# A change to a kernel

A Trainium2 kernel in Tile for eight cores. Each change is traced through the code before it is run; then its result is given, and at the end why.

## The inputs

From the reference program:

~~~python
kernel_name = 'mk_xattn_ffn_d1_seqx_r2_0ffeea'
~~~

The reference program's inputs, by name, type and shape, before any split over the cores:

~~~text
x: bfloat16 [4, 1024, 512]
ctx_1024: bfloat16 [4, 1024, 512]
L0_xattn_Wq: bfloat16 [512, 512]
L0_xattn_Wk: bfloat16 [512, 512]
L0_xattn_Wv: bfloat16 [512, 512]
L0_xattn_bv: bfloat16 [512]
L0_xattn_Wo: bfloat16 [512, 512]
L0_xattn_bo: bfloat16 [512]
L0_ffn_controller: bfloat16 [512, 32, 4]
L0_ffn_f1: bfloat16 [512, 32, 4, 32]
L0_ffn_bias: bfloat16 [32, 4, 32]
L0_ffn_f2: bfloat16 [32, 4, 32, 512]
~~~

## The kernel

This version passes the check below.

~~~python
from collections import deque
import numpy as np
import ml_dtypes
import concourse.bass as bass
from concourse import mybir
from concourse.kernels.custom_comms.operand import get_peer_info
from concourse.libnrt import PhysicalAddress
from concourse.replica_groups import logical_to_physical_core_id
FP32 = mybir.dt.float32
BF16 = mybir.dt.bfloat16
ACT = mybir.ActivationFunctionType
ALU = mybir.AluOpType
AX = mybir.AxisListType
ENG = mybir.EngineType
SCALE = float(1.0 / np.sqrt(32.0))
EPS = 1e-5
DEN_MIN = 1e-15
DEN_MAX = 1e15
GROUPS = [list(range(8))]
C_BM = 0
C_REP = C_BM + 128
C_GM = C_REP + 1024
C_IND = C_GM + 256
C_ONE = C_IND + 1024
C_TIE = C_ONE + 128
C_BD = C_TIE + 256
C_E0 = C_BD
C_END = C_E0 + 128
def input_shard_spec():
    pair = ("core_a", "core_b")
    return {
        "x": (pair, None, None),
        "ctx_1024": (pair, None, None),
        "L0_xattn_Wk": ("hbm", None),
        "L0_xattn_Wv": ("hbm", None),
        "L0_xattn_bv": ("hbm",),
    }
def _const_table():
    c = np.zeros((128, C_END), np.float32)
    p = np.arange(128)[:, None]
    r = np.arange(128)[None]
    c[:, C_BM:C_REP] = (p // 32) == (r % 32) // 8
    for q in range(8):
        c[:, C_REP + 128 * q : C_REP + 128 * (q + 1)] = p == 16 * q + 4 * (r // 32) + (r % 32) // 8
    t = np.arange(256)[None]
    c[:, C_GM:C_IND] = (p % 8) == (t // 32)
    cc = np.arange(512)[None]
    for b in range(2):
        c[:, C_IND + 512 * b : C_IND + 512 * (b + 1)] = p == 16 * b + cc // 32
    c[:, C_ONE:C_TIE] = 1.0
    c[0, C_TIE:C_BD] = np.tile(np.linspace(0.0, 1e-6, 32, dtype=np.float32), 8)
    c[0, C_E0:C_END] = 1.0
    return c.astype(ml_dtypes.bfloat16)
def _mask_table():
    m = np.zeros((2, 128, 2, 2, 64), np.float32)
    c = np.arange(64)
    for h in range(2):
        s = 64 * (c // 32) + 32 * h + c % 32
        m[h] = (np.arange(128)[:, None] < s[None])[:, None, None]
        m[h, 0, 1, 0, 0] = 1.0
    return m.reshape(256, 256).astype(ml_dtypes.bfloat16)
def _causal_table():
    p = np.arange(128)
    t = np.arange(1024)
    m = np.zeros((2, 128, 4, 1024), np.float32)
    for h in range(2):
        for T in range(4):
            row = 256 * T + 64 * (p // 32) + 32 * h + p % 32
            m[h, :, T] = np.where(t[None] < row[:, None], 0.0, -1e30)
    m[0, 0, 0, 0] = 0.0
    return m.reshape(256, 4096).astype(ml_dtypes.bfloat16)
def kernel(tc, ins, outs):
    nc = tc.nc
    x, ctx, out = ins["x"], ins["ctx_1024"], outs[0]
    h = nc.sync.partition_id() % 2
    consts = nc.inline_tensor(_const_table(), name="own_consts")
    eye = nc.inline_tensor(np.eye(128).astype(ml_dtypes.bfloat16), name="own_eye")
    bounce = nc.dram_tensor("own_bounce", [128, 8, 512], BF16)
    causal = nc.inline_tensor(_causal_table(), name="own_causal")
    masks = nc.inline_tensor(_mask_table(), name="own_masks")
    with (
        tc.sbuf_pool(name="w", bufs=1) as wp,
        tc.sbuf_pool(name="work", bufs=2) as kp,
        tc.psum_pool(name="ps", bufs=1) as pp,
    ):
        clock = {"t": 0.0, "mm": 0}
        def mm_tile(dt=FP32):
            clock["mm"] += 1
            return pp.tile([128, 512], dt, name="mm", tag="mm", bufs=3)
        ident = wp.tile([128, 128], BF16, name="ident")
        cst = wp.tile([128, C_END], BF16, name="cst")
        msk = wp.tile([128, 2, 2, 64], BF16, name="msk")
        x_sb = wp.tile([128, 4, 512], BF16, name="x_sb")
        every = [wp.tile([128, 8, 512], BF16, name="every%d" % u) for u in range(2)]
        wkT = wp.tile([128, 4, 256], BF16, name="wkT")
        wvT = wp.tile([128, 4, 256], BF16, name="wvT")
        wqT = wp.tile([128, 4, 512], BF16, name="wqT")
        woT = wp.tile([128, 4, 512], BF16, name="woT")
        ctxT = wp.tile([128, 4, 1024], BF16, name="ctxT", tag="C")
        xv = x[0].rearrange("(T j two r) d -> j two r T d", T=4, j=4, two=2, r=32)
        wq = ins["L0_xattn_Wq"]
        wo = ins["L0_xattn_Wo"]
        bv = wp.tile([128, 256], BF16, name="bv")
        bo = wp.tile([128, 512], BF16, name="bo")
        ctl = wp.tile([128, 4, 128], BF16, name="ctl")
        bia = wp.tile([128, 128], BF16, name="bia")
        hs = nc.scalar.partition_id() % 2
        for j in range(3):
            nc.scalar.dma_start(out=x_sb[32 * j : 32 * j + 32], in_=xv[j, bass.ds(hs, 1)].rearrange("o r T d -> (o r) T d"))
        nc.sync.dma_start_transpose(out=ctxT[:, :, 0:512], in_=ctx[0, 0:512, :])
        nc.sync.dma_start_transpose(out=wkT[:], in_=ins["L0_xattn_Wk"][:, :])
        nc.sync.dma_start_transpose(out=wqT[:, :, 0:256], in_=wq[bass.ds(h * 256, 256), :])
        nc.sync.dma_start_transpose(out=wvT[:], in_=ins["L0_xattn_Wv"][:, :])
        nc.sync.dma_start_transpose(out=ctxT[:, :, 512:1024], in_=ctx[0, 512:1024, :])
        nc.sync.dma_start_transpose(out=wqT[:, :, 256:512], in_=wq[bass.ds((1 - h) * 256, 256), :])
        nc.sync.dma_start_transpose(out=woT[:, 0:2], in_=wo[:, bass.ds(h * 256, 256)])
        nc.sync.dma_start_transpose(out=woT[:, 2:4], in_=wo[:, bass.ds((1 - h) * 256, 256)])
        nc.scalar.preload_act_table_set("natural_log_exp_and_others")
        f1 = wp.tile([128, 4, 4096], BF16, name="f1")
        f2 = wp.tile([128, 32, 512], BF16, name="f2")
        f1v = ins["L0_ffn_f1"].rearrange("(k p) e s f -> p k (e s f)", p=128)
        f2v = ins["L0_ffn_f2"].rearrange("e s f d -> (s f) e d")
        eps_t = wp.tile([128, 1], FP32, name="eps_t")
        nc.vector.memset(eps_t[:], EPS)
        xn = wp.tile([128, 4, 512], BF16, name="xn", tag="D")
        xnT = wp.tile([128, 4, 512], BF16, name="xnT", tag="E")
        QT = wp.tile([128, 4, 512], BF16, name="QT")
        KTs = [wp.tile([128, 2, 2, 512], BF16, name="KT%d" % i) for i in range(2)]
        Vs = [wp.tile([128, 8, 8, 33], BF16, name="V%d" % i) for i in range(2)]
        attnT = wp.tile([128, 4, 512], BF16, name="attnT")
        x1 = wp.tile([128, 4, 512], FP32, name="x1")
        xb = wp.tile([128, 2, 512], FP32, name="xb")
        recs = wp.tile([128, 2, 4, 2, 4], FP32, name="recs")
        x2 = wp.tile([128, 4, 512], BF16, name="x2", tag="D")
        x2T = wp.tile([128, 4, 512], BF16, name="x2T", tag="E")
        yout = wp.tile([128, 4, 512], BF16, name="yout")
        state = {"evac": 0}
        def evac(out_ap, in_ap, eng=None):
            if eng is None:
                state["evac"] += 1
                eng = "v" if state["evac"] % 2 else "s"
            if eng == "v":
                nc.vector.tensor_copy(out=out_ap, in_=in_ap)
            else:
                nc.scalar.copy(out=out_ap, in_=in_ap)
        def transpose8(dst, c0, srcs, eng=None):
            n = len(srcs)
            clock["mm"] += 1
            ps = pp.tile([128, 1024], BF16, name="mm", tag="mm", bufs=3)
            for i, src in enumerate(srcs):
                for k in range(4):
                    nc.tensor.transpose(ps[:, 512 * i + 128 * k : 512 * i + 128 * k + 128], src[:, 128 * k : 128 * k + 128], ident[:])
            evac(
                dst[:, :, c0 : c0 + 128 * n].rearrange("p k (i c) -> p i k c", i=n),
                ps[:, 0 : 512 * n].rearrange("p (i k c) -> p i k c", i=n, k=4), eng,
            )
        def ln_stats(src, Ts):
            n = len(Ts)
            mv = kp.tile([128, n, 2], FP32, name="mv%d" % n)
            for i, T in enumerate(Ts):
                st = kp.tile([128, 6], FP32, name="st", bufs=4)
                nc.vector.bn_stats(out=st[:], in_=src[:, T])
                nc.vector.bn_aggr(out=mv[:, i], in_=st[:])
            rs = kp.tile([128, n], FP32, name="rs%d" % n)
            nc.scalar.activation(out=rs[:], in_=mv[:, :, 1], func=ACT.Ln, bias=eps_t[:])
            nc.scalar.activation(out=rs[:], in_=rs[:], func=ACT.Exp, scale=-0.5)
            return mv, rs
        def ln_apply(dst, src, Ts, mv, rs):
            for i, T in enumerate(Ts):
                nc.vector.tensor_scalar(
                    out=dst[:, T], in0=src[:, T], scalar1=mv[:, i, 0:1], scalar2=rs[:, i : i + 1],
                    op0=ALU.subtract, op1=ALU.mult,
                )
        def blocks(src2d):
            return [src2d[:, 128 * k : 128 * k + 128] for k in range(4)]
        def q_proj(m, half, eng="v"):
            ps = mm_tile()
            c = slice(256 * half, 256 * half + 256)
            for k in range(4):
                nc.tensor.matmul(ps[:, 0:256], lhsT=wqT[:, k, 128 * m : 128 * m + 128], rhs=xnT[:, k, c], start=k == 0, stop=k == 3)
            evac(QT[:, m, c], ps[:, 0:256], eng)
            yield 0.55, 0.0, False
        def k_proj(m, c, eng=None):
            ps = mm_tile()
            for k in range(4):
                nc.tensor.matmul(
                    ps[:], lhsT=wkT[:, k, 128 * m : 128 * m + 128], rhs=ctxT[:, k, 512 * c : 512 * c + 512],
                    start=k == 0, stop=k == 3,
                )
                if k == 1:
                    yield 0.55, 0.0, True
            evac(KTs[0][:, c, m], ps[:], eng)
            yield 0.55, 0.0, False
        def v_proj(t2):
            ps = mm_tile()
            for u in range(2):
                t = 2 * t2 + u
                for k in range(4):
                    nc.tensor.matmul(
                        ps[:, 256 * u : 256 * u + 256], lhsT=ctxT[:, k, 128 * t : 128 * t + 128], rhs=wvT[:, k],
                        start=k == 0 and u == 0, stop=k == 3, skip_group_check=True,
                    )
                if u == 0:
                    yield 0.6, 0.0, True
            nc.vector.tensor_tensor(
                out=Vs[0][:, 2 * t2 : 2 * t2 + 2, :, 0:32],
                in0=ps[:].rearrange("p (u a c) -> p u a c", u=2, a=8),
                in1=bv[:].rearrange("p (a c) -> p a c", a=8).unsqueeze(1).broadcast_to([128, 2, 8, 32]), op=ALU.add,
            )
            yield 0.6, 0.0, False
        def unit_qk(m, half, tp):
            base = 256 * half
            off = max(0, 128 * tp - base)
            KT = KTs[m // 2]
            s = [pp.tile([128, 2, 2, 256], FP32, name="s", tag="s", bufs=2) for _ in range(2)]
            for u in range(2):
                for hd in range(4):
                    r = 32 * hd
                    t = 2 * tp + u
                    nc.tensor.matmul(
                        s[hd // 2][:, hd % 2, u, off:256],
                        lhsT=KT[r : r + 32, t // 4, m % 2, 128 * (t % 4) : 128 * (t % 4) + 128],
                        rhs=QT[r : r + 32, m, base + off : base + 256],
                        start=True, stop=True, tile_position=(r, 0),
                    )
            return s
        def unit_exp(m, half, tp, hp, s, pt):
            off = max(0, 128 * tp - 256 * half)
            hs = slice(2 * hp, 2 * hp + 2)
            nc.scalar.activation(out=pt[:, hs, :, off:256], in_=s[:, :, :, off:256], func=ACT.Exp, scale=SCALE)
        def unit_mask(m, half, tp, pt):
            off = 128 * tp - 256 * half
            if off < 0:
                return
            nc.gpsimd.memset(pt[:, :, 1, off : off + 64], 0.0)
            for u in range(2):
                c = off + 64 * u
                nc.gpsimd.tensor_tensor(
                    out=pt[:, :, u, c : c + 64], in0=pt[:, :, u, c : c + 64],
                    in1=msk[:, 1 if tp == 0 else 0, u].unsqueeze(1).broadcast_to([128, 4, 64]), op=ALU.mult,
                )
        def unit_pv(m, half, tp, pt, pv):
            off = max(0, 128 * tp - 256 * half)
            V = Vs[m // 2]
            nt = 2 * half + 2
            for u in range(2):
                t = 2 * tp + u
                for sb in range(off // 128, 2):
                    for a in range(4):
                        nc.tensor.matmul(
                            pv[:, sb, a], lhsT=pt[:, a, u, 128 * sb : 128 * sb + 128], rhs=V[:, t, 4 * (m % 2) + a, :],
                            start=(t == 0 and sb == 0 and a == 0), stop=(u == 1 and tp == min(nt - 1, 2 * half + sb)), skip_group_check=True,
                        )
        def unit_norm(m, half, pv):
            rec = recs[:, half, m]
            nc.vector.reciprocal(out=rec, in_=pv[:, :, :, 32])
            at = kp.tile([128, 2, 128], BF16, name="at")
            nc.vector.tensor_tensor(
                out=at[:].rearrange("p b (a c) -> p b a c", a=4), in0=pv[:, :, :, 0:32],
                in1=rec.unsqueeze(3).broadcast_to([128, 2, 4, 32]), op=ALU.mult,
            )
            return at
        def unit_out(m, half, at):
            ps = mm_tile(BF16)
            for sb in range(2):
                nc.tensor.transpose(ps[:, 128 * sb : 128 * sb + 128], at[:, sb], ident[:])
            evac(attnT[:, m, 256 * half : 256 * half + 256], ps[:, 0:256], "v")
        class Stream:
            def __init__(self, gen):
                self.gen, self.ready, self.hold, self.done = gen, 0.0, None, False
            def step(self):
                before = clock["mm"]
                r = next(self.gen, None)
                if r is None:
                    self.done = True
                    self.hold = None
                    return
                clock["t"] = max(clock["t"], self.ready) + r[0]
                self.ready = clock["t"] + r[1]
                if not r[2]:
                    self.hold = None
                elif self.hold is None:
                    self.hold = before
        def settle(streams, n, but=None):
            for st in streams:
                while st is not but and st.hold is not None and clock["mm"] + n - st.hold > 3:
                    st.step()
        def run_filler(streams, until, heat=False):
            while clock["t"] < until:
                for st in streams:
                    if not st.done and st.ready <= clock["t"] + 0.05:
                        settle(streams, 2, st)
                        st.step()
                        break
                else:
                    if heat:
                        settle(streams, 1)
                        ps = mm_tile()
                        while clock["t"] < until:
                            nc.tensor.matmul(ps[:], lhsT=warm[:, 0:128], rhs=warm[:], start=True, stop=True)
                            clock["t"] += 0.27
                    return
        def attention(units, dues, streams, after):
            pend = deque()
            pv = {}
            late = deque()
            act = 0.0
            def flush():
                m, half, tp, pt = pend.popleft()
                if tp == 0:
                    pv[m, half] = pp.tile([128, 2, 4, 33], FP32, name="pv", tag="pv", bufs=1)
                unit_pv(m, half, tp, pt, pv[m, half])
                clock["t"] += 0.3
                if tp == 2 * half + 1:
                    late.append((m, half, unit_norm(m, half, pv.pop((m, half)))))
                    after(m, half)
            for i, (m, half, tp) in enumerate(units):
                while dues and dues[0][0] <= i:
                    st = dues.popleft()[1]
                    while not st.done:
                        settle(streams, 1, st)
                        st.step()
                pt = kp.tile([128, 4, 2, 256], BF16, name="pt", bufs=3)
                s = unit_qk(m, half, tp)
                for hp in range(2):
                    unit_exp(m, half, tp, hp, s[hp], pt)
                unit_mask(m, half, tp, pt)
                full = 128 * tp - 256 * half <= 0
                clock["t"] = max(clock["t"], act) + 0.4
                act = clock["t"] + (2.05 if full else 1.2)
                if late:
                    settle(streams, 1)
                    unit_out(*late.popleft())
                    clock["t"] += 0.2
                if len(pend) > 1:
                    flush()
                pend.append((m, half, tp, pt))
                print(i, clock, act, len(dues))
                run_filler([st for _, st in dues] + streams, act - 0.3, True)
            while pend or late:
                out = late.popleft() if late else None
                if pend:
                    flush()
                if out:
                    settle(streams, 1)
                    unit_out(*out)
                run_filler(streams, clock["t"] + 0.5)
        flags = wp.tile([128, 8, 16], BF16, name="flags")
        def share_range_check():
            ends = kp.tile([128, 4], FP32, name="ends", bufs=1)
            flat = recs[:].rearrange("p h m b a -> p (h m b a)")
            nc.vector.tensor_reduce(out=ends[:, 0:1], in_=flat, axis=AX.X, op=ALU.min)
            nc.vector.tensor_reduce(out=ends[:, 1:2], in_=flat, axis=AX.X, op=ALU.max)
            nc.vector.tensor_scalar(out=ends[:, 2:3], in0=ends[:, 0:1], scalar1=1.0 / DEN_MAX, scalar2=None, op0=ALU.is_ge)
            nc.vector.tensor_scalar(out=ends[:, 3:4], in0=ends[:, 1:2], scalar1=1.0 / DEN_MIN, scalar2=None, op0=ALU.is_le)
            good = wp.tile([128, 16], BF16, name="good")
            nc.vector.tensor_tensor(
                out=good[:], in0=ends[:, 2:3].broadcast_to([128, 16]), in1=ends[:, 3:4].broadcast_to([128, 16]), op=ALU.mult,
            )
            with tc.collective(replica_groups=GROUPS, shared_outs=[flags[:]], sems=1) as cc:
                cc.remote_dma_broadcast_einops(flags[:], good[:], remote_sem=cc.sems[0], repeat="R p f -> S p R f")
                cc.wait_inc(cc.sems[0], 16, acquire=[flags[:]])
        def rows_in_range():
            worst = kp.tile([128, 1], BF16, name="worst", bufs=1)
            nc.vector.tensor_reduce(out=worst[:], in_=flags[:].rearrange("p r f -> p (r f)"), axis=AX.X, op=ALU.min)
            ps = mm_tile()
            nc.tensor.matmul(ps[:, 0:1], lhsT=cst[:, C_ONE : C_ONE + 128], rhs=worst[:], start=True, stop=True)
            count = kp.tile([128, 1], mybir.dt.int32, name="count", bufs=1)
            nc.vector.tensor_copy(out=count[:], in_=ps[:, 0:1])
            return count
        def attention_with_max():
            with tc.For_i(0, 4, 1) as T:
                rows = bass.ds(T * 128, 128)
                hide = kp.tile([128, 1024], BF16, name="hide", tag="inner", bufs=1)
                nc.sync.dma_start(out=hide[:], in_=causal[bass.ds(h * 128, 128), bass.ds(T * 1024, 1024)])
                qs = kp.tile([128, 4, 128], BF16, name="qs", tag="perm")
                nc.vector.tensor_copy(out=qs[:], in_=QT[:, :, rows])
                for m in range(4):
                    at = kp.tile([128, 128], BF16, name="at")
                    for a in range(4):
                        rr = 32 * a
                        ps = pp.tile([128, 1024], FP32, name="s", tag="s", bufs=2)
                        for c in range(2):
                            nc.tensor.matmul(
                                ps[:, 512 * c : 512 * c + 512], lhsT=qs[rr : rr + 32, m],
                                rhs=KTs[m // 2][rr : rr + 32, c, m % 2],
                                start=True, stop=True, tile_position=(rr, 0),
                            )
                        sc = kp.tile([128, 1024], FP32, name="sc", tag="pt", bufs=3)
                        nc.vector.tensor_tensor(out=sc[:], in0=ps[:], in1=hide[:], op=ALU.add)
                        col = kp.tile([128, 4], FP32, name="col")
                        nc.vector.tensor_reduce(out=col[:, 0:1], in_=sc[:], axis=AX.X, op=ALU.max)
                        nc.vector.tensor_scalar(out=col[:, 1:2], in0=col[:, 0:1], scalar1=-SCALE, scalar2=None, op0=ALU.mult)
                        pr = kp.tile([128, 1024], BF16, name="pr", tag="pt", bufs=3)
                        nc.scalar.activation(out=pr[:], in_=sc[:], func=ACT.Exp, scale=SCALE, bias=col[:, 1:2])
                        nc.vector.tensor_reduce(out=col[:, 2:3], in_=pr[:], axis=AX.X, op=ALU.add)
                        nc.vector.reciprocal(out=col[:, 3:4], in_=col[:, 2:3])
                        pst = pp.tile([128, 1024], BF16, name="mm", tag="mm", bufs=3)
                        for k in range(8):
                            nc.tensor.transpose(pst[:, 128 * k : 128 * k + 128], pr[:, 128 * k : 128 * k + 128], ident[:])
                        prT = kp.tile([128, 1024], BF16, name="prT", tag="pt", bufs=3)
                        nc.vector.tensor_copy(out=prT[:], in_=pst[:])
                        po = pp.tile([128, 32], FP32, name="pv", tag="pv", bufs=1)
                        for k in range(8):
                            nc.tensor.matmul(
                                po[:], lhsT=prT[:, 128 * k : 128 * k + 128], rhs=Vs[m // 2][:, k, 4 * (m % 2) + a, 0:32],
                                start=k == 0, stop=k == 7,
                            )
                        nc.vector.tensor_scalar(out=at[:, rr : rr + 32], in0=po[:], scalar1=col[:, 3:4], scalar2=None, op0=ALU.mult)
                    ps = mm_tile(BF16)
                    nc.tensor.transpose(ps[:, 0:128], at[:], ident[:])
                    nc.vector.tensor_copy(out=attnT[:, m, rows], in_=ps[:, 0:128])
        def ffn_steps(half):
            T0, c0 = 2 * half, 256 * half
            Ts = (T0, T0 + 1)
            engs = ("s", "v") if half else ("v", "v")
            for T in Ts:
                ps = mm_tile()
                if half:
                    nc.tensor.matmul(ps[:], lhsT=ident[:], rhs=x_sb[:, T], start=True, stop=False)
                    nc.tensor.matmul(ps[:], lhsT=cst[:, C_E0:C_END], rhs=bo[:], start=False, stop=False)
                for k in range(4):
                    nc.tensor.matmul(ps[:], lhsT=attnT[:, k, 128 * T : 128 * T + 128], rhs=woT[:, k], start=k == 0 and not half, stop=k == 3)
                    if k == 1:
                        yield 0.6, 0.0, True
                st = kp.tile([128, 6], FP32, name="st", bufs=4)
                if half:
                    nc.vector.bn_stats(out=st[:], in_=ps[:])
                    nc.scalar.copy(out=x1[:, T], in_=ps[:])
                else:
                    nc.vector.tensor_tensor(out=x1[:, T], in0=ps[:], in1=xb[:, T], op=ALU.add)
                    nc.vector.bn_stats(out=st[:], in_=x1[:, T])
                mv = kp.tile([128, 2], FP32, name="mv1")
                nc.vector.bn_aggr(out=mv[:], in_=st[:])
                rs = kp.tile([128, 1], FP32, name="rs1")
                nc.scalar.activation(out=rs[:], in_=mv[:, 1:2], func=ACT.Ln, bias=eps_t[:])
                nc.scalar.activation(out=rs[:], in_=rs[:], func=ACT.Exp, scale=-0.5)
                nc.vector.tensor_scalar(
                    out=x2[:, T], in0=x1[:, T], scalar1=mv[:, 0:1], scalar2=rs[:], op0=ALU.subtract, op1=ALU.mult,
                )
                yield 0.6, (0.0 if T == T0 else 1.2 if half else 4.0), False
            perm = kp.tile([128, 256], BF16, name="perm")
            permT = kp.tile([128, 2, 128], BF16, name="permT", bufs=1)
            def choose(i, n):
                w = 128 * n
                lg = mm_tile()
                for k in range(4):
                    nc.tensor.matmul(
                        lg[:, 0:w], lhsT=ctl[:, k], rhs=x2T[:, k, c0 + 128 * i : c0 + 128 * i + w], start=k == 0, stop=False,
                    )
                nc.tensor.matmul(lg[:, 0:w], lhsT=cst[:, C_ONE : C_ONE + 128], rhs=cst[:, C_TIE : C_TIE + w], start=False, stop=True)
                gmax = kp.tile([128, 8], FP32, name="gmax")
                lgv = lg[:, 0:w].rearrange("p (g t) -> p g t", t=32)
                nc.vector.tensor_reduce(out=gmax[:, 0 : 4 * n], in_=lgv, axis=AX.X, op=ALU.max)
                nc.vector.tensor_tensor(
                    out=perm[:, 128 * i : 128 * i + w].rearrange("p (g t) -> p g t", t=32), in0=lgv,
                    in1=gmax[:, 0 : 4 * n].unsqueeze(2).broadcast_to([128, 4 * n, 32]), op=ALU.is_equal,
                )
            def turn(i, n):
                ps = mm_tile(BF16)
                for u in range(n):
                    nc.tensor.transpose(ps[:, 128 * u : 128 * u + 128], perm[:, 128 * (i + u) : 128 * (i + u) + 128], ident[:])
                nc.vector.tensor_copy(out=permT[:, i : i + n], in_=ps[:, 0 : 128 * n].rearrange("p (u c) -> p u c", u=n))
            if half:
                transpose8(x2T, 128 * T0, [x2[:, T0]], "s")
                yield 0.35, 0.7, False
                choose(0, 1)
                yield 0.6, 0.3, False
                transpose8(x2T, 128 * T0 + 128, [x2[:, T0 + 1]], "s")
                yield 0.35, 0.7, False
                turn(0, 1)
                choose(1, 1)
                yield 0.7, 0.2, False
            else:
                transpose8(x2T, 128 * T0, [x2[:, T] for T in Ts], "v")
                yield 0.6, 1.0, False
                choose(0, 2)
                yield 0.9, 1.8, False
                turn(0, 2)
                yield 0.2, 0.7, False
            pm = wp.tile([128, 8, 256], BF16, name="pm") if half else None
            def combine_matrix(q2):
                ps = mm_tile()
                for v in range(2):
                    q = 2 * q2 + v
                    nc.tensor.matmul(
                        ps[:, 256 * v : 256 * v + 256], lhsT=cst[:, C_REP + 128 * q : C_REP + 128 * q + 128], rhs=perm[:],
                        start=True, stop=True,
                    )
                nc.vector.tensor_tensor(
                    out=pm[:, 2 * q2 : 2 * q2 + 2], in0=ps[:].rearrange("p (v c) -> p v c", v=2),
                    in1=cst[:, C_GM : C_GM + 256].unsqueeze(1).broadcast_to([128, 2, 256]), op=ALU.mult,
                )
            disp = wp.tile([128, 8, 4, 128], BF16, name="disp", tag="C")
            for g in range(0, 8, 2):
                if half:
                    if g == 4:
                        turn(1, 1)
                        combine_matrix(0)
                        combine_matrix(1)
                    big = pp.tile([128, 2, 512], FP32, name="s", tag="s", bufs=2)
                    pss = [big[:, 0], big[:, 1]]
                else:
                    pss = [mm_tile()[:], mm_tile()[:]]
                for k in range(4):
                    for a in range(2):
                        r = 32 * ((g + a) % 4)
                        nc.tensor.matmul(
                            pss[a][:, 128 * k : 128 * k + 128], lhsT=x2[r : r + 32, T0 + g // 4, 128 * k : 128 * k + 128],
                            rhs=permT[r : r + 32, g // 4], start=True, stop=True, tile_position=(r, 0),
                        )
                if half:
                    evac(disp[:, g : g + 2].rearrange("p a k c -> p a (k c)"), big[:], "v" if g == 2 else "s")
                    if g > 2:
                        combine_matrix(g // 2)
                else:
                    for a in range(2):
                        evac(disp[:, g + a].rearrange("p k c -> p (k c)"), pss[a], "v")
                yield 0.5, (0.3 if half else 1.0), False
            inner = kp.tile([128, 32, 32], BF16, name="inner", bufs=1)
            for b in range(2):
                ps = mm_tile()
                for e in range(16):
                    for k in range(4):
                        ee = 16 * b + e
                        nc.tensor.matmul(
                            ps[:, 32 * e : 32 * e + 32], lhsT=f1[:, k, 128 * ee : 128 * ee + 128],
                            rhs=disp[:, :, k, 4 * ee : 4 * ee + 4].rearrange("p g s -> p s g"), start=(e == 0 and k == 0), stop=False, skip_group_check=True,
                        )
                    if e % 4 == 3 and (half == 0 or e == 7):
                        yield 0.35, 0.0, True
                nc.tensor.matmul(ps[:], lhsT=bia[:], rhs=cst[:, C_IND + 512 * b : C_IND + 512 * b + 512], start=False, stop=True, skip_group_check=True)
                nc.vector.scalar_tensor_tensor(
                    out=inner[:, 16 * b : 16 * b + 16].rearrange("p (a e) c -> p a (e c)", a=4),
                    in0=ps[:].rearrange("p (a c) -> p a c", a=4), scalar=0.0,
                    in1=cst[:, C_BM:C_REP].unsqueeze(1).broadcast_to([128, 4, 128]), op0=ALU.max, op1=ALU.mult,
                )
                yield 0.35, (1.3 if b else 0.0), False
            inter = wp.tile([128, 8, 512], BF16, name="inter")
            for q in range(0, 8, 2):
                if half:
                    big = pp.tile([128, 2, 512], FP32, name="s", tag="s", bufs=2)
                    pss = [big[:, 0], big[:, 1]]
                else:
                    pss = [mm_tile()[:], mm_tile()[:]]
                for v in range(2):
                    for a in range(4):
                        e = 4 * (q + v) + a
                        nc.tensor.matmul(
                            pss[v][32 * a : 32 * a + 32], lhsT=inner[:, e], rhs=f2[:, e], start=True, stop=True, tile_position=(0, 32 * a),
                        )
                if half:
                    evac(inter[:, q : q + 2], big[:], "sv"[q // 2 % 2])
                else:
                    for v in range(2):
                        evac(inter[:, q + v], pss[v], "vs"[v])
                    if q % 4:
                        nc.sync.dma_start(
                            out=bounce[:].rearrange("(q c) g d -> (c g) q d", q=8)[:, q - 2 : q + 2], in_=inter[:, q - 2 : q + 2],
                        )
                yield 0.8, 0.5, False
            if not half:
                sets = wp.tile([128, 8, 512], BF16, name="sets")
                for i in range(2):
                    nc.sync.dma_start(out=sets[64 * i : 64 * i + 64], in_=bounce[64 * i : 64 * i + 64])
                yield 0.0, 5.0, False
            for u in range(2):
                ps = mm_tile()
                if half:
                    for q in range(8):
                        nc.tensor.matmul(ps[:], lhsT=pm[:, q, 128 * u : 128 * u + 128], rhs=inter[:, q], start=q == 0, stop=q == 7)
                else:
                    for j in range(4):
                        nc.tensor.matmul(
                            ps[32 * j : 32 * j + 32], lhsT=perm[:, 128 * u + 32 * j : 128 * u + 32 * j + 32], rhs=sets[:, 4 * u + j],
                            start=True, stop=True, tile_position=(0, 32 * j),
                        )
                nc.vector.tensor_tensor(out=yout[:, T0 + u], in0=ps[:], in1=x1[:, T0 + u], op=ALU.add)
                yield 0.5, 0.0, False
        def route(arm, r):
            phys = logical_to_physical_core_id(arm.logical - arm.logical % 8 + r, arm.node_id_4)
            return get_peer_info(arm.pa, PhysicalAddress.from_phys(phys, node_id=arm.node_id_4))
        def pair_exchange(part):
            K = [t[:, part] for t in KTs]
            V = [t[:, 4 * part : 4 * part + 4] for t in Vs]
            with tc.collective(replica_groups=GROUPS, shared_outs=[K[1], V[1]], sems=2, alternate_barrier_sems=True) as cc:
                for arm in tc.SwitchCoreId([ENG.Pool], n=256):
                    to = route(arm, arm.logical % 8 ^ 1)
                    kw = dict(pid=to.peer_pid, routing_id=to.peer_routing_id, dma_engine_mask=to.peer_dma_mask)
                    cc.remote_dma(K[1], K[0], remote_sem=cc.sems[0], **kw)
                    cc.remote_dma(V[1], V[0], remote_sem=cc.sems[1], **kw)
                for k in (2 * part, 2 * part + 1):
                    nc.gpsimd.memset(f1[0:1, k, 0:1], 0.0)
                    nc.sync.dma_start(out=f1[:, k], in_=f1v[:, k])
                for k in range(4 * part):
                    nc.gpsimd.memset(f2[0:1, 8 * k, 0:1], 0.0)
                    nc.sync.dma_start(out=f2[:, 8 * k : 8 * k + 8], in_=f2v[:, 8 * k : 8 * k + 8])
                cc.wait_inc(cc.sems[0], 16, acquire=[K[1]])
                cc.wait_inc(cc.sems[1], 16, acquire=[V[1]])
        ov = out.rearrange("b (T j two r) d -> T j r b two d", T=4, j=4, two=2, r=32)
        def gather(half, clear=False):
            with tc.collective(replica_groups=GROUPS, shared_outs=[e[:] for e in every], sems=2, alternate_barrier_sems=True) as cc:
                for u in range(2):
                    src = yout[:, 2 * half + u]
                    for arm in tc.SwitchCoreId([ENG.Pool], n=256):
                        me = arm.logical % 8
                        if me:
                            to = route(arm, 0)
                            cc.remote_dma(
                                every[u][:, me], src, remote_sem=cc.sems[u],
                                pid=to.peer_pid, routing_id=to.peer_routing_id, dma_engine_mask=to.peer_dma_mask,
                            )
                            if clear:
                                nc.gpsimd.memset(every[u][:], 0.0)
                            continue
                        cc.wait_entry_barrier(synchronizes=[every[u][:]])
                        total = 0
                        for r in range(1, 8):
                            phys = logical_to_physical_core_id(arm.logical + r, arm.node_id_4)
                            frm = PhysicalAddress.from_phys(phys, node_id=arm.node_id_4)
                            total += bin(get_peer_info(frm, arm.pa).peer_dma_mask).count("1")
                        nc.gpsimd.tensor_copy(out=every[u][:, 0], in_=src)
                        cc.wait_inc(cc.sems[u], total, acquire=[every[u][:]])
                    for j in range(4):
                        for w in range(2):
                            (nc.scalar if half and w else nc.sync).dma_start(
                                out=ov[2 * half + u, j, :, :, w],
                                in_=every[u][32 * j : 32 * j + 32].rearrange("p (b two) d -> p b two d", two=2)[:, :, w],
                            )
        with tc.manual_schedule(engines={ENG.PE, ENG.Pool}):
            hp = nc.gpsimd.partition_id() % 2
            nc.gpsimd.dma_start(out=x_sb[96:128], in_=xv[3, bass.ds(hp, 1)].rearrange("o r T d -> (o r) T d"))
            nc.gpsimd.dma_start(out=ident[:], in_=eye[:, :])
            nc.gpsimd.dma_start(out=bo[:], in_=ins["L0_xattn_bo"][:].unsqueeze(0).broadcast_to([128, 512]))
            nc.gpsimd.dma_start(out=bv[:], in_=ins["L0_xattn_bv"][:].unsqueeze(0).broadcast_to([128, 256]))
            nc.gpsimd.dma_start(out=msk[:], in_=masks[bass.ds(hp * 128, 128)].rearrange("p (i a c) -> p i a c", i=2, a=2))
            nc.gpsimd.memset(bia[:], 0.0)
            nc.gpsimd.memset(Vs[0][:, :, :, 32:33], 1.0)
            warm = wp.tile([128, 512], BF16, name="warm")
            nc.vector.memset(warm[:], 0.0)
            ps = mm_tile()
            for _ in range(9):
                nc.tensor.matmul(ps[:], lhsT=warm[:, 0:128], rhs=warm[:], start=True, stop=True)
            def xn_t(T, eng=None):
                transpose8(xnT, 128 * T, [xn[:, T], xn[:, T + 1]], eng)
            def ln(T):
                mv, rs = ln_stats(x_sb, (T, T + 1))
                ln_apply(xn, x_sb, (T, T + 1), mv, rs)
            ln(0)
            for T in range(2):
                nc.gpsimd.tensor_tensor(out=xb[:, T], in0=x_sb[:, T], in1=bo[:], op=ALU.add)
            nc.gpsimd.dma_start(out=cst[:], in_=consts[:, :])
            nc.gpsimd.dma_start(out=ctl[:], in_=ins["L0_ffn_controller"].rearrange("(k p) e s -> p k (e s)", p=128))
            nc.gpsimd.dma_start(out=bia[0:32], in_=ins["L0_ffn_bias"].rearrange("e s f -> e (s f)"))
            def now(gen):
                for _ in gen:
                    pass
            def piece(cost, f, *a):
                f(*a)
                yield cost, 0.0, False
            now(k_proj(0, 0, "s"))
            now(k_proj(1, 0, "s"))
            xn_t(0, "v")
            now(v_proj(0))
            now(q_proj(0, 0, "s"))
            now(v_proj(1))
            dues = deque()
            for due, gen in (
                (1, piece(0.0, pair_exchange, 0)),
                (2, q_proj(1, 0, "v")),
                (4, q_proj(2, 0, "v")),
                (5, piece(0.0, ln, 2)),
                (6, q_proj(3, 0, "v")),
                (8, piece(0.6, xn_t, 2, "v")),
                (8, q_proj(0, 1, "v")),
                (10, k_proj(0, 1, "v")),
                (11, k_proj(1, 1, "v")),
                (12, v_proj(2)),
                (12, v_proj(3)),
                (12, piece(0.0, pair_exchange, 1)),
                (12, q_proj(1, 1, "v")),
                (16, q_proj(2, 1, "v")),
                (20, q_proj(3, 1, "v")),
            ):
                dues.append((due, Stream(gen)))
            units = [(m, 0, tp) for m in range(4) for tp in range(2)] + [(m, 1, tp) for m in range(4) for tp in range(4)]
            small = Stream(ffn_steps(0))
            small.ready = 1e9
            def after(m, half):
                if (m, half) == (3, 0):
                    print("SMALL", clock)
                    small.ready = clock["t"] + 2.0
            attention(units, dues, [small], after)
            big = Stream(ffn_steps(1))
            print("ATT", clock)
            sent, count = False, None
            n = 0
            while not big.done:
                if small.done or big.ready <= clock["t"] + 0.05 and small.ready > clock["t"] + 0.05:
                    settle([small], 2)
                    big.step()
                    n += 1
                elif small.ready <= clock["t"] + 0.05:
                    settle([big], 2)
                    small.step()
                else:
                    clock["t"] = min(big.ready, small.ready)
                if n >= 6 and small.done and not sent:
                    sent = True
                    share_range_check()
                    gather(0, clear=True)
                if n >= 16 and sent and count is None:
                    count = rows_in_range()
            print("END", clock, n, small.done, sent)
            assert sent and count is not None
            gather(1)
            safe = nc.values_load(count[0:1, 0:1], min_val=0, max_val=128)
            with tc.If(safe < 128, preferred_fallthrough_block=False):
                attention_with_max()
                for half in range(2):
                    for _ in ffn_steps(half):
                        pass
                    gather(half)
~~~

## The check

Each version is built for the chip and then run in the instruction-level simulator with its race detector on. The run must end, and the outputs must be finite and agree with the reference within bounds. A version can fail by a data race, a semaphore race, a deadlock, NaN or inf, wrong values, a read of memory that it has not written, or a refusal by the build. The simulator fills memory that was never written with NaN and refuses most reads of bytes that still belong to an earlier tile. Tile gives a tile its slot at its first write; tiles of one tag take their slots in the order in which the code first writes them, while other ready work may be reordered; a deadlock over slots is found when the kernel is built.

## Change 1, to the kernel above

~~~diff
--- before.py
+++ after.py
@@ -23,9 +23,8 @@
 C_IND = C_GM + 256
 C_ONE = C_IND + 1024
 C_TIE = C_ONE + 128
-C_BD = C_TIE + 256
-C_E0 = C_BD
-C_END = C_E0 + 128
+C_BD = C_TIE + 128
+C_END = C_BD
 def input_shard_spec():
     pair = ("core_a", "core_b")
     return {
@@ -48,8 +47,7 @@
     for b in range(2):
         c[:, C_IND + 512 * b : C_IND + 512 * (b + 1)] = p == 16 * b + cc // 32
     c[:, C_ONE:C_TIE] = 1.0
-    c[0, C_TIE:C_BD] = np.tile(np.linspace(0.0, 1e-6, 32, dtype=np.float32), 8)
-    c[0, C_E0:C_END] = 1.0
+    c[0, C_TIE:C_BD] = np.tile(np.linspace(0.0, 1e-6, 32, dtype=np.float32), 4)
     return c.astype(ml_dtypes.bfloat16)
 def _mask_table():
     m = np.zeros((2, 128, 2, 2, 64), np.float32)
@@ -91,7 +89,7 @@
         cst = wp.tile([128, C_END], BF16, name="cst")
         msk = wp.tile([128, 2, 2, 64], BF16, name="msk")
         x_sb = wp.tile([128, 4, 512], BF16, name="x_sb")
-        every = [wp.tile([128, 8, 512], BF16, name="every%d" % u) for u in range(2)]
+        every = [wp.tile([128, 8, 512], BF16, name="every%d" % u) for u in range(3)]
         wkT = wp.tile([128, 4, 256], BF16, name="wkT")
         wvT = wp.tile([128, 4, 256], BF16, name="wvT")
         wqT = wp.tile([128, 4, 512], BF16, name="wqT")
@@ -285,6 +283,12 @@
             for st in streams:
                 while st is not but and st.hold is not None and clock["mm"] + n - st.hold > 3:
                     st.step()
+        def heater(until, streams):
+            settle(streams, 1)
+            ps = mm_tile()
+            while clock["t"] < until:
+                nc.tensor.matmul(ps[:], lhsT=wkT[:, 0, 0:128], rhs=wkT[:, 0:2], start=True, stop=True)
+                clock["t"] += 0.27
         def run_filler(streams, until, heat=False):
             while clock["t"] < until:
                 for st in streams:
@@ -294,11 +298,7 @@
                         break
                 else:
                     if heat:
-                        settle(streams, 1)
-                        ps = mm_tile()
-                        while clock["t"] < until:
-                            nc.tensor.matmul(ps[:], lhsT=warm[:, 0:128], rhs=warm[:], start=True, stop=True)
-                            clock["t"] += 0.27
+                        heater(until, streams)
                     return
         def attention(units, dues, streams, after):
             pend = deque()
@@ -418,7 +418,7 @@
                 ps = mm_tile()
                 if half:
                     nc.tensor.matmul(ps[:], lhsT=ident[:], rhs=x_sb[:, T], start=True, stop=False)
-                    nc.tensor.matmul(ps[:], lhsT=cst[:, C_E0:C_END], rhs=bo[:], start=False, stop=False)
+                    nc.tensor.matmul(ps[:], lhsT=cst[0:1, C_ONE : C_ONE + 128], rhs=bo[0:1], start=False, stop=False)
                 for k in range(4):
                     nc.tensor.matmul(ps[:], lhsT=attnT[:, k, 128 * T : 128 * T + 128], rhs=woT[:, k], start=k == 0 and not half, stop=k == 3)
                     if k == 1:
@@ -438,7 +438,7 @@
                 nc.vector.tensor_scalar(
                     out=x2[:, T], in0=x1[:, T], scalar1=mv[:, 0:1], scalar2=rs[:], op0=ALU.subtract, op1=ALU.mult,
                 )
-                yield 0.6, (0.0 if T == T0 else 1.2 if half else 4.0), False
+                yield 0.6, (0.0 if T == T0 else 1.2 if half else 3.4), False
             perm = kp.tile([128, 256], BF16, name="perm")
             permT = kp.tile([128, 2, 128], BF16, name="permT", bufs=1)
             def choose(i, n):
@@ -448,7 +448,7 @@
                     nc.tensor.matmul(
                         lg[:, 0:w], lhsT=ctl[:, k], rhs=x2T[:, k, c0 + 128 * i : c0 + 128 * i + w], start=k == 0, stop=False,
                     )
-                nc.tensor.matmul(lg[:, 0:w], lhsT=cst[:, C_ONE : C_ONE + 128], rhs=cst[:, C_TIE : C_TIE + w], start=False, stop=True)
+                nc.tensor.matmul(lg[:, 0:w], lhsT=cst[:, C_ONE : C_ONE + 128], rhs=cst[:, C_TIE : C_TIE + 128].unsqueeze(1).broadcast_to([128, n, 128]), start=False, stop=True)
                 gmax = kp.tile([128, 8], FP32, name="gmax")
                 lgv = lg[:, 0:w].rearrange("p (g t) -> p g t", t=32)
                 nc.vector.tensor_reduce(out=gmax[:, 0 : 4 * n], in_=lgv, axis=AX.X, op=ALU.max)
@@ -473,11 +473,11 @@
                 yield 0.7, 0.2, False
             else:
                 transpose8(x2T, 128 * T0, [x2[:, T] for T in Ts], "v")
-                yield 0.6, 1.0, False
+                yield 0.6, 0.8, False
                 choose(0, 2)
-                yield 0.9, 1.8, False
+                yield 0.7, 1.0, False
                 turn(0, 2)
-                yield 0.2, 0.7, False
+                yield 0.2, 0.5, False
             pm = wp.tile([128, 8, 256], BF16, name="pm") if half else None
             def combine_matrix(q2):
                 ps = mm_tile()
@@ -516,7 +516,7 @@
                 else:
                     for a in range(2):
                         evac(disp[:, g + a].rearrange("p k c -> p (k c)"), pss[a], "v")
-                yield 0.5, (0.3 if half else 1.0), False
+                yield 0.5, (0.3 if half else 0.6), False
             inner = kp.tile([128, 32, 32], BF16, name="inner", bufs=1)
             for b in range(2):
                 ps = mm_tile()
@@ -537,6 +537,13 @@
                 )
                 yield 0.35, (1.3 if b else 0.0), False
             inter = wp.tile([128, 8, 512], BF16, name="inter")
+            sums = []
+            def combine(qs):
+                for u in range(2):
+                    if len(sums) < 2:
+                        sums.append(mm_tile())
+                    for q in qs:
+                        nc.tensor.matmul(sums[u][:], lhsT=pm[:, q, 128 * u : 128 * u + 128], rhs=inter[:, q], start=q == 0, stop=q == 7)
             for q in range(0, 8, 2):
                 if half:
                     big = pp.tile([128, 2, 512], FP32, name="s", tag="s", bufs=2)
@@ -558,18 +565,22 @@
                         nc.sync.dma_start(
                             out=bounce[:].rearrange("(q c) g d -> (c g) q d", q=8)[:, q - 2 : q + 2], in_=inter[:, q - 2 : q + 2],
                         )
-                yield 0.8, 0.5, False
+                if half and q > 2:
+                    combine((q - 4, q - 3))
+                yield 0.8, (0.0 if half else 0.4), half == 1
             if not half:
-                sets = wp.tile([128, 8, 512], BF16, name="sets")
+                sets = wp.tile([128, 8, 512], BF16, name="sets", tag="S")
                 for i in range(2):
                     nc.sync.dma_start(out=sets[64 * i : 64 * i + 64], in_=bounce[64 * i : 64 * i + 64])
                 yield 0.0, 5.0, False
             for u in range(2):
-                ps = mm_tile()
                 if half:
-                    for q in range(8):
-                        nc.tensor.matmul(ps[:], lhsT=pm[:, q, 128 * u : 128 * u + 128], rhs=inter[:, q], start=q == 0, stop=q == 7)
+                    if u == 0:
+                        combine((4, 5))
+                        combine((6, 7))
+                    ps = sums[u]
                 else:
+                    ps = mm_tile()
                     for j in range(4):
                         nc.tensor.matmul(
                             ps[32 * j : 32 * j + 32], lhsT=perm[:, 128 * u + 32 * j : 128 * u + 32 * j + 32], rhs=sets[:, 4 * u + j],
@@ -599,33 +610,37 @@
                 cc.wait_inc(cc.sems[1], 16, acquire=[V[1]])
         ov = out.rearrange("b (T j two r) d -> T j r b two d", T=4, j=4, two=2, r=32)
         def gather(half, clear=False):
-            with tc.collective(replica_groups=GROUPS, shared_outs=[e[:] for e in every], sems=2, alternate_barrier_sems=True) as cc:
+            slots = every[0:2] if not half else [every[2], wp.tile([128, 8, 512], BF16, name="every3", tag="S")]
+            with tc.collective(replica_groups=GROUPS, shared_outs=[e[:] for e in slots], sems=2, alternate_barrier_sems=True) as cc:
                 for u in range(2):
                     src = yout[:, 2 * half + u]
+                    all8 = slots[u]
                     for arm in tc.SwitchCoreId([ENG.Pool], n=256):
                         me = arm.logical % 8
                         if me:
                             to = route(arm, 0)
                             cc.remote_dma(
-                                every[u][:, me], src, remote_sem=cc.sems[u],
+                                all8[:, me], src, remote_sem=cc.sems[u],
                                 pid=to.peer_pid, routing_id=to.peer_routing_id, dma_engine_mask=to.peer_dma_mask,
                             )
                             if clear:
-                                nc.gpsimd.memset(every[u][:], 0.0)
+                                nc.gpsimd.memset(all8[:], 0.0)
+                                if u:
+                                    nc.gpsimd.memset(every[2][:], 0.0)
                             continue
-                        cc.wait_entry_barrier(synchronizes=[every[u][:]])
+                        cc.wait_entry_barrier(synchronizes=[all8[:]])
                         total = 0
                         for r in range(1, 8):
                             phys = logical_to_physical_core_id(arm.logical + r, arm.node_id_4)
                             frm = PhysicalAddress.from_phys(phys, node_id=arm.node_id_4)
                             total += bin(get_peer_info(frm, arm.pa).peer_dma_mask).count("1")
-                        nc.gpsimd.tensor_copy(out=every[u][:, 0], in_=src)
-                        cc.wait_inc(cc.sems[u], total, acquire=[every[u][:]])
+                        nc.gpsimd.tensor_copy(out=all8[:, 0], in_=src)
+                        cc.wait_inc(cc.sems[u], total, acquire=[all8[:]])
                     for j in range(4):
                         for w in range(2):
                             (nc.scalar if half and w else nc.sync).dma_start(
                                 out=ov[2 * half + u, j, :, :, w],
-                                in_=every[u][32 * j : 32 * j + 32].rearrange("p (b two) d -> p b two d", two=2)[:, :, w],
+                                in_=all8[32 * j : 32 * j + 32].rearrange("p (b two) d -> p b two d", two=2)[:, :, w],
                             )
         with tc.manual_schedule(engines={ENG.PE, ENG.Pool}):
             hp = nc.gpsimd.partition_id() % 2
@@ -636,11 +651,11 @@
             nc.gpsimd.dma_start(out=msk[:], in_=masks[bass.ds(hp * 128, 128)].rearrange("p (i a c) -> p i a c", i=2, a=2))
             nc.gpsimd.memset(bia[:], 0.0)
             nc.gpsimd.memset(Vs[0][:, :, :, 32:33], 1.0)
-            warm = wp.tile([128, 512], BF16, name="warm")
-            nc.vector.memset(warm[:], 0.0)
+            warm = yout[:, 0]
+            nc.vector.memset(warm, 0.0)
             ps = mm_tile()
             for _ in range(9):
-                nc.tensor.matmul(ps[:], lhsT=warm[:, 0:128], rhs=warm[:], start=True, stop=True)
+                nc.tensor.matmul(ps[:], lhsT=warm[:, 0:128], rhs=warm, start=True, stop=True)
             def xn_t(T, eng=None):
                 transpose8(xnT, 128 * T, [xn[:, T], xn[:, T + 1]], eng)
             def ln(T):
@@ -696,7 +711,9 @@
             sent, count = False, None
             n = 0
             while not big.done:
-                if small.done or big.ready <= clock["t"] + 0.05 and small.ready > clock["t"] + 0.05:
+                if small.done and big.ready > clock["t"] + 0.2:
+                    heater(big.ready, [big])
+                elif small.done or big.ready <= clock["t"] + 0.05 and small.ready > clock["t"] + 0.05:
                     settle([small], 2)
                     big.step()
                     n += 1
@@ -704,7 +721,7 @@
                     settle([big], 2)
                     small.step()
                 else:
-                    clock["t"] = min(big.ready, small.ready)
+                    heater(min(big.ready, small.ready), [small, big])
                 if n >= 6 and small.done and not sent:
                     sent = True
                     share_range_check()
~~~

### Trace

1. Hunks in order.
 - Constants: the tie row shrinks from 256 to 128 columns and `C_E0` goes, so `C_END` = 2688.
 - `every` gains a third [128,8,512] BF16 tile.
 - `heater` replaces the filler loop and uses `wkT` instead of `warm`.
 - The bias matmul has K=1 (`cst[0:1]`, `bo[0:1]`), and the tie operand is broadcast with `n`.
 - Several yield delays shrink.
 - `combine` keeps two `mm` tiles in `sums` across the q yields, which now hold for half 1.
 - `sets` gets tag "S".
 - `gather(1)` uses `every[2]` and a new `every3` with tag "S"; the non-zero arms also clear `every[2]`.
 - `warm` becomes `yout[:, 0]`, and the tail loop heats.

2. Constants. `C_BM`=0, `C_REP`=128, `C_GM`=1152, `C_IND`=1408, `C_ONE`=2432, `C_TIE`=2560, `C_BD`=2688. The tie row is 32 values times 4 = 128, which fits. For n=2 the rhs is [128,2,128] with step 0, 256 columns into `lg[:, 0:256]`; for n=1 it is 128. The old row repeated every 32 columns, so the values match. Row 0 of `C_ONE` is 1.0, so K=1 times `bo[0:1]` adds bo to all 128 rows, as the E0 row did. Both operands start at partition 0.

3. Does SBUF still fit? Bytes per partition, small tiles padded to 32.
 - w pool: ident 256, cst 5376, msk 512, x_sb 4096, every 24576, wkT and wvT 4096, wqT and woT 8192, C 8192, bv/bo/ctl/bia 2816: 58112.
 - f1 and f2 65536, eps 32, D/E/QT 12288, KTs 8192, Vs 8448, attnT 4096, x1 8192, xb 4096, recs 256, yout 4096: 173344.
 - pm 4096, inter 8192, S 8192, flags and good 288: 194112.
 - work pool: pt 12288, at 1024, inner 2048, perm (sized by qs) 2048, permT 512, st 128, mv2/rs2/mv1/rs1/gmax/col 384, ends/worst/count 96: 18528.
 - The total is 212640. The Trainium skill's SBUF page gives about 208 KiB usable after the DMA scratch, 212992. It fits by about 200 bytes.

4. `warm = yout[:, 0]`: the vector memset writes it and nine matmuls read it; `yout[:, T0 + u]` is written later by the final adds, a write after read that Tile orders. `heater` reads `wkT[:, 0:2]`, [128,2,256] = 512 columns, filled by its transpose DMA and never overwritten. Its output is one 2 KiB bank that nobody reads.

5. Can `sums` starve the three `mm` slots? In half 1 the step at q=0 allocates from tag "s" only and sets hold = H, the current count. q=2 allocates no mm. q=4 calls `combine((0,1))` and takes two mm tiles, count H+2. q=6 runs (2,3). Then u=0 runs (4,5) and (6,7), and each sum is read by its add. A heater before that sees H+2+1-H = 3, not above 3, and takes the third slot; a next one gets 4 > 3 and steps `big` forward first. A step of `small` with n=2 gets 4 > 3 and also pushes `big`. The held yields have delay 0.0, so `big.ready` equals the clock and the heater is not entered from the first branch. No slot cycle appears.

6. Does each sum get all q once? The calls are (0,1), (2,3), (4,5), (6,7), each for u=0 and 1; start at q=0, stop at q=7. The two sums sit in separate tiles, so separate banks; per the PSUM page of the Trainium skill, `first_mm` clears only the bank of its own output. `inter[:, q]` is evacuated in an earlier step or ordered by Tile. PSUM totals 3 + 4 + 1 = 8 banks.

7. Can the `assert sent and count is not None` fire? The yields of `big` are 4 + 4 + 4 + 4 + 4 + 2 = 22; n=16 falls after the second inner block, before any hold of the q loop. Steps made in `settle` are not counted, but they need `small` to be live. `small` becomes ready two microseconds after unit (3,0), with about fourteen units left, and its delays were cut, so it ends earlier than before. `rows_in_range` then takes one mm tile, with at most two held. The exact clock cannot be formed here, but the printed lines do not point to a failure.

8. `gather(0, clear=True)`: slots are `every[0:2]`. Core 0 copies column 0 and receives 1 to 7. Cores 1 to 7 memset both, and at u=1 also `every[2]`. The output DMAs stand outside the switch, so all eight cores read `all8`; every byte has a writer on every core.

9. `gather(1)`, u=0, `every[2]`: core 0 writes column 0 by `tensor_copy` and gets seven columns remotely, with `wait_inc` on the total. Cores 1 to 7 read the zeros of the gather(0) clear. It closes on `nc.gpsimd.memset(every[2][:], 0.0)`.

10. `gather(1)`, u=1, `every3`: who writes these bytes, under this name, on cores 1 to 7? The arm issues `cc.remote_dma(all8[:, me], src, ...)`, which lands on core 0 (`to = route(arm, 0)`). Then `if clear:` is false, since the call is `gather(1)`, and `continue`. No local write exists, and no peer sends to these cores. Then `in_=all8[32 * j : 32 * j + 32]` is read by all cores, all 8 columns.

11. Which data lies there? Tag "S" has one slot (`bufs=1`), last filled by `sets[64 * i : 64 * i + 64]` from `bounce`. Those bytes are finite but belong to `sets`. Could the first write of `every3` make them new? The only local write is `tensor_copy(out=all8[:, 0])` in core 0's arm, and that covers one column. The simulator refuses most reads of bytes still belonging to an earlier tile, so on cores 1 to 7 the output DMA likely meets a refusal. Whether the collective marks its `shared_outs` as written is not shown, but the clears kept for the other slots suggest it does not.

12. Reuse on core 0: remote writes into `every3` must follow the readers of `sets`. `shared_outs` and the entry barrier name the tile, and `small` is done before `gather(1)`. The fallback under `tc.If` uses the same tags in program order and is not reached with rows in range.

13. Weighing: space, slots, sums and constants close. The remaining fault is the `every3` read on the seven cores without a write, which would be met on every schedule at the last gather. The forecast is a refused read of stale tile bytes; the doubt is whether the ownership check sees these cores' bytes as the collective's.

Verdict before the run: it reads memory that it has not written, or goes out of bounds (chance of passing: 33 in 100).

### Result

The version read memory that it had not written, or went out of bounds.

~~~text
concourse.bass_interp.WorkerFailure: Worker process crashed during simulation: 4 (exit code 1), 5 (exit code 1), 6 (exit code 1), 7 (exit code 1), 8 (exit code 1)
Worker 4 raised RuntimeError: Attempt to read data for sbuf tensor every3_4206 (id: 111) accessed memory that's potentially conflicting with
- sets_2504 (line 572, id: 95)
(The other workers' errors are in this exception's `raised`, and on stderr.)
~~~

## Trying a fix

Steps 10 and 11 hold. `every3_4206` is the new tag "S" tile, `sets_2504` its earlier holder, and workers 4 to 8 fail at that read. The non-zero arms of `gather(1)` must write the tile at `u` = 1, in the fallback too.

~~~diff
--- before.py
+++ after.py
@@ -624,8 +624,8 @@
                                 pid=to.peer_pid, routing_id=to.peer_routing_id, dma_engine_mask=to.peer_dma_mask,
                             )
-                            if clear:
+                            if clear or (half and u):
                                 nc.gpsimd.memset(all8[:], 0.0)
-                                if u:
-                                    nc.gpsimd.memset(every[2][:], 0.0)
+                            if clear and u:
+                                nc.gpsimd.memset(every[2][:], 0.0)
                             continue
                         cc.wait_entry_barrier(synchronizes=[all8[:]])
~~~

Cores 1 to 7 now write all eight columns of `every3` before their output DMAs read them, and core 0 keeps its copy and its seven receptions. No peer sends to those seven cores, so the memset meets no remote write. Space is unchanged. What remains open is the reuse of the "S" slot on core 0, where remote writes must follow the readers of `sets`, and a value fault that the stopped run may have hidden. Chance of passing: 80 in 100.

The patched version passed the check.

The run confirms that the clear at `u` = 1 of `gather(1)` removes the refusal; it was not run on a chip. This is a cure, since the bytes become zeros. The fallback's clear is not proven. "workers 4 to 8 fail at that read" goes too far: five workers exited, but only worker 4's error is printed.

## Why change 1 failed

The check itself states the rule: most reads of bytes that still belong to an earlier tile are refused. Before the change `gather(1)` used the same two `every` tiles that `gather(0, clear=True)` had cleared on the sending cores, so its missing clear did no harm.

The refusal is the simulator's check, and nothing printed shows a chip making it. Without it the output DMA would copy finite leftovers into those cores' `out` instead of zeros. The printed lines do not say whether the `out` of cores other than 0 is used, so harm is unclear.

The trace in hindsight. The forecast was right, and by the true cause. Steps 10 and 11 decided it and hold. So do the recounts: 212640 bytes against about 208 KiB, 22 yields, 8 banks. The result settles the doubt left in steps 11 and 13: declaring the tile in `shared_outs` did not count as a write on the reported core. Step 7 rested on a clock that it did not form; the patched version passes with the scheduling untouched, which supports it.

To carry over. When a gather's landing buffer becomes a new tile, on a reused tag or not, check on every core, the senders included, which line writes it before code after the switch reads it; a clear made for the old buffer does not cover the new one.
